# Last expert tile's contribution moved from an accumulating scatter DMA to a one-hot matmul, with a smaller reordering in the Pool queue

A Trainium2 kernel in raw Bass, reviewed for correctness before it was run.

## The reference

~~~python
import numpy as np
import jax
import jax.numpy as jnp
def _softmax(x, axis=-1):
    return jax.nn.softmax(x, axis=axis)
def _gelu(x):
    return jax.nn.gelu(x, approximate=True)
def _silu(x):
    return jax.nn.silu(x)
def _sigmoid(x):
    return jax.nn.sigmoid(x)
def _layernorm(x, axis=-1, eps=1e-05):
    m = jnp.mean(x, axis=axis, keepdims=True)
    v = jnp.var(x, axis=axis, keepdims=True)
    return (x - m) / jnp.sqrt(v + eps)
def _scatter_add(tgt, idx, src, axis=0):
    return tgt.at[idx].add(src)
def _segment_sum(src, seg, n):
    return jax.ops.segment_sum(src, seg, n)
kernel_name = 'mk_decoder_postln_d1_seqx_r8_076132'
def setup_inputs(seed: int=0):
    np.random.seed(seed)
    _w = jnp.asarray
    def _rec_inputs():
        import jax
        import jax.numpy as jnp
        _rk = jax.random.key(seed)
        x = -0.0003929 + 0.9999 * jax.random.normal(jax.random.fold_in(_rk, 1), (16, 56, 256), jnp.float32)
        _lenS = 56 - jax.random.randint(jax.random.fold_in(_rk, 7), (16,), 0, max(1, 56 // 4) + 1, jnp.int32)
        _lenS2 = 1500 - jax.random.randint(jax.random.fold_in(_rk, 8), (16,), 0, max(1, 1500 // 4) + 1, jnp.int32)
        _ctx_2048P = jax.random.normal(jax.random.fold_in(_rk, 11), (16, 16, 256), jnp.float32)
        _ctx_2048c = jax.random.dirichlet(jax.random.fold_in(_rk, 511), 0.3 * jnp.ones((16,), jnp.float32), (16, 1500))
        _ctx_2048t = jnp.einsum('bsk,bkd->bsd', _ctx_2048c, _ctx_2048P)
        _ctx_2048t = _ctx_2048t * jax.lax.rsqrt(jnp.mean(jnp.square(_ctx_2048t)) + 1e-12) * 0.953939
        ctx_2048 = -0.000514642 + 1.00011 * (_ctx_2048t + 0.3 * jax.random.normal(jax.random.fold_in(_rk, 611), (16, 1500, 256), jnp.float32))
        return (x, ctx_2048)
    x, ctx_2048 = _rec_inputs()
    def _L0_attn_setup():
        import jax, jax.numpy as jnp
        import numpy as np
        EMB = 256
        HEADS = 16
        HEAD_DIM = EMB // HEADS
        MIN_WINDOW = 64
        MAX_WINDOW = 32
        ROPE_BASE = 10000.0
        def _rotate_half(t):
            x1 = t[..., ::2]
            x2 = t[..., 1::2]
            return jnp.stack((-x2, x1), axis=-1).reshape(t.shape)
        def _rope_tables(seq_len, dtype):
            inv_freq = 1.0 / ROPE_BASE ** (jnp.arange(0, HEAD_DIM, 2, dtype=jnp.float32) / HEAD_DIM)
            pos = jnp.arange(seq_len, dtype=jnp.float32)
            freqs = jnp.outer(pos, inv_freq)
            emb = jnp.concatenate([freqs, freqs], axis=-1)
            return (jnp.cos(emb)[None, None].astype(dtype), jnp.sin(emb)[None, None].astype(dtype))
        def _forward(x, w_qkv, w_out, w_c1, w_c2):
            B, S, _ = x.shape
            scale = HEAD_DIM ** (-0.5)
            qkv = x @ w_qkv.T
            qkv = qkv.reshape(B, S, 3, HEADS, HEAD_DIM).transpose(2, 0, 3, 1, 4)
            q, k, v = (qkv[0], qkv[1], qkv[2])
            cos, sin = _rope_tables(S, x.dtype)
            q = q * cos + _rotate_half(q) * sin
            k = k * cos + _rotate_half(k) * sin
            scores = jnp.einsum('bhqd,bhkd->bhqk', q, k) * scale
            var = jnp.var(x.reshape(B, -1), axis=1, ddof=1)
            var_norm = jax.nn.sigmoid(var * 10.0 - 5.0)
            x_mean = x.mean(axis=1)
            hidden = jax.nn.silu(x_mean @ w_c1.T)
            learned = jax.nn.sigmoid(hidden @ w_c2.T)[:, 0]
            complexity = (var_norm + learned) / 2.0
            window_f = MIN_WINDOW + complexity * (MAX_WINDOW - MIN_WINDOW)
            window = window_f.mean().astype(jnp.int32)
            window = jnp.maximum(jnp.minimum(window, S), MIN_WINDOW)
            pos = jnp.arange(S)
            rel = pos[:, None] - pos[None, :]
            keep = (rel >= 0) & (rel < window)
            scores = jnp.where(keep[None, None], scores, -jnp.inf)
            attn = jax.nn.softmax(scores, axis=-1)
            out = jnp.einsum('bhqk,bhkd->bhqd', attn, v)
            out = out.transpose(0, 2, 1, 3).reshape(B, S, EMB)
            return out @ w_out.T
        key = jax.random.key(seed)
        ks = jax.random.split(key, 5)
        B, S = (2, 256)
        x = jax.random.normal(ks[0], (B, S, EMB), dtype=jnp.float32)
        w_qkv = jax.random.normal(ks[1], (3 * EMB, EMB), dtype=jnp.float32) * EMB ** (-0.5)
        w_out = jax.random.normal(ks[2], (EMB, EMB), dtype=jnp.float32) * EMB ** (-0.5)
        w_c1 = jax.random.normal(ks[3], (EMB // 4, EMB), dtype=jnp.float32) * 0.1 * EMB ** (-0.5)
        w_c2 = jax.random.normal(ks[4], (1, EMB // 4), dtype=jnp.float32) * 0.1 * (EMB // 4) ** (-0.5)
        return {'x': x, 'w_qkv': w_qkv, 'w_out': w_out, 'w_c1': w_c1, 'w_c2': w_c2}
    _L0_attn_all = _L0_attn_setup()
    _L0_attn_in = {k: v for k, v in _L0_attn_all.items() if k in ('w_qkv', 'w_out', 'w_c1', 'w_c2')}
    del _L0_attn_all
    def _L0_xattn_setup():
        import jax, jax.numpy as jnp
        import numpy as np
        NUM_HEADS = 16
        def _qdq(x):
            s = jnp.maximum(jnp.max(jnp.abs(x), axis=-1, keepdims=True) / 127.0, 1e-08)
            return jnp.clip(jnp.round(x / s), -127.0, 127.0) * s
        key = jax.random.key(seed)
        ks = jax.random.split(key, 8)
        B, N, M, D = (2, 512, 64, 256)
        w_std = 0.02
        return {'x': jax.random.normal(ks[0], (B, N, D), jnp.float32), 'cond': jax.random.normal(ks[1], (B, M, D), jnp.float32), 'wq': jax.random.normal(ks[2], (D, D), jnp.float32) * w_std, 'bq': jax.random.normal(ks[3], (D,), jnp.float32) * w_std, 'wkv': jax.random.normal(ks[4], (2 * D, D), jnp.float32) * w_std, 'bkv': jax.random.normal(ks[5], (2 * D,), jnp.float32) * w_std, 'wp': jax.random.normal(ks[6], (D, D), jnp.float32) * w_std, 'bp': jax.random.normal(ks[7], (D,), jnp.float32) * w_std}
    _L0_xattn_all = _L0_xattn_setup()
    _L0_xattn_in = {k: v for k, v in _L0_xattn_all.items() if k in ('wq', 'bq', 'wkv', 'bkv', 'wp', 'bp')}
    del _L0_xattn_all
    def _L0_ffn_setup():
        import jax, jax.numpy as jnp
        import numpy as np
        B, S, D, F, E, K = (2, 256, 256, 1024, 8, 2)
        key = jax.random.key(seed)
        k0, k1, k2, k3 = jax.random.split(key, 4)
        scale = lambda k, shape, fan_in: jax.random.normal(k, shape, jnp.float32) * fan_in ** (-0.5)
        return {'inputs': jax.random.normal(k0, (B, S, D), jnp.float32), 'gate_w': scale(k1, (D, E), D), 'gate_b': jnp.zeros((E,), jnp.float32), 'w1': scale(k2, (E, D, F), D), 'b1': jnp.zeros((E, F), jnp.float32), 'w2': scale(k3, (E, F, D), F), 'b2': jnp.zeros((E, D), jnp.float32)}
    _L0_ffn_all = _L0_ffn_setup()
    _L0_ffn_in = {k: v for k, v in _L0_ffn_all.items() if k in ('gate_w', 'gate_b', 'w1', 'b1', 'w2', 'b2')}
    del _L0_ffn_all
    return {'x': x, 'ctx_2048': ctx_2048, 'L0_attn_w_qkv': _L0_attn_in['w_qkv'], 'L0_attn_w_out': _L0_attn_in['w_out'], 'L0_attn_w_c1': _L0_attn_in['w_c1'], 'L0_attn_w_c2': _L0_attn_in['w_c2'], 'L0_xattn_wq': _L0_xattn_in['wq'], 'L0_xattn_bq': _L0_xattn_in['bq'], 'L0_xattn_wkv': _L0_xattn_in['wkv'], 'L0_xattn_bkv': _L0_xattn_in['bkv'], 'L0_xattn_wp': _L0_xattn_in['wp'], 'L0_xattn_bp': _L0_xattn_in['bp'], 'L0_ffn_gate_w': _L0_ffn_in['gate_w'], 'L0_ffn_gate_b': _L0_ffn_in['gate_b'], 'L0_ffn_w1': _L0_ffn_in['w1'], 'L0_ffn_b1': _L0_ffn_in['b1'], 'L0_ffn_w2': _L0_ffn_in['w2'], 'L0_ffn_b2': _L0_ffn_in['b2']}
def reference(x, ctx_2048, L0_attn_w_qkv, L0_attn_w_out, L0_attn_w_c1, L0_attn_w_c2, L0_xattn_wq, L0_xattn_bq, L0_xattn_wkv, L0_xattn_bkv, L0_xattn_wp, L0_xattn_bp, L0_ffn_gate_w, L0_ffn_gate_b, L0_ffn_w1, L0_ffn_b1, L0_ffn_w2, L0_ffn_b2):
    import jax
    import jax.numpy as jnp
    def _L0_attn_ref(x, w_qkv, w_out, w_c1, w_c2):
        import jax, jax.numpy as jnp
        import numpy as np
        EMB = 256
        HEADS = 16
        HEAD_DIM = EMB // HEADS
        MIN_WINDOW = 64
        MAX_WINDOW = 32
        ROPE_BASE = 10000.0
        def _rotate_half(t):
            x1 = t[..., ::2]
            x2 = t[..., 1::2]
            return jnp.stack((-x2, x1), axis=-1).reshape(t.shape)
        def _rope_tables(seq_len, dtype):
            inv_freq = 1.0 / ROPE_BASE ** (jnp.arange(0, HEAD_DIM, 2, dtype=jnp.float32) / HEAD_DIM)
            pos = jnp.arange(seq_len, dtype=jnp.float32)
            freqs = jnp.outer(pos, inv_freq)
            emb = jnp.concatenate([freqs, freqs], axis=-1)
            return (jnp.cos(emb)[None, None].astype(dtype), jnp.sin(emb)[None, None].astype(dtype))
        def _forward(x, w_qkv, w_out, w_c1, w_c2):
            B, S, _ = x.shape
            scale = HEAD_DIM ** (-0.5)
            qkv = x @ w_qkv.T
            qkv = qkv.reshape(B, S, 3, HEADS, HEAD_DIM).transpose(2, 0, 3, 1, 4)
            q, k, v = (qkv[0], qkv[1], qkv[2])
            cos, sin = _rope_tables(S, x.dtype)
            q = q * cos + _rotate_half(q) * sin
            k = k * cos + _rotate_half(k) * sin
            scores = jnp.einsum('bhqd,bhkd->bhqk', q, k) * scale
            var = jnp.var(x.reshape(B, -1), axis=1, ddof=1)
            var_norm = jax.nn.sigmoid(var * 10.0 - 5.0)
            x_mean = x.mean(axis=1)
            hidden = jax.nn.silu(x_mean @ w_c1.T)
            learned = jax.nn.sigmoid(hidden @ w_c2.T)[:, 0]
            complexity = (var_norm + learned) / 2.0
            window_f = MIN_WINDOW + complexity * (MAX_WINDOW - MIN_WINDOW)
            window = window_f.mean().astype(jnp.int32)
            window = jnp.maximum(jnp.minimum(window, S), MIN_WINDOW)
            pos = jnp.arange(S)
            rel = pos[:, None] - pos[None, :]
            keep = (rel >= 0) & (rel < window)
            scores = jnp.where(keep[None, None], scores, -jnp.inf)
            attn = jax.nn.softmax(scores, axis=-1)
            out = jnp.einsum('bhqk,bhkd->bhqd', attn, v)
            out = out.transpose(0, 2, 1, 3).reshape(B, S, EMB)
            return out @ w_out.T
        return _forward(x, w_qkv, w_out, w_c1, w_c2)
    def _L0_xattn_ref(x, cond, wq, bq, wkv, bkv, wp, bp):
        import jax, jax.numpy as jnp
        import numpy as np
        NUM_HEADS = 16
        def _qdq(x):
            s = jnp.maximum(jnp.max(jnp.abs(x), axis=-1, keepdims=True) / 127.0, 1e-08)
            return jnp.clip(jnp.round(x / s), -127.0, 127.0) * s
        B, N, C = x.shape
        M = cond.shape[1]
        H = NUM_HEADS
        Dh = C // H
        q = _qdq(x) @ _qdq(wq).T + bq
        kv = cond @ wkv.T + bkv
        k, v = jnp.split(kv, 2, axis=-1)
        q = q.reshape(B, N, H, Dh)
        k = k.reshape(B, M, H, Dh)
        v = v.reshape(B, M, H, Dh)
        scale = 1.0 / np.sqrt(Dh)
        attn = jax.nn.softmax(jnp.einsum('bnhd,bmhd->bhnm', q, k) * scale, axis=-1)
        o = jnp.einsum('bhnm,bmhd->bnhd', attn, v).reshape(B, N, C)
        out = _qdq(o) @ _qdq(wp).T + bp
        return out
    def _L0_ffn_ref(inputs, gate_w, gate_b, w1, b1, w2, b2):
        import jax, jax.numpy as jnp
        import numpy as np
        B, S, D, F, E, K = (2, 256, 256, 1024, 8, 2)
        x = inputs.reshape(-1, inputs.shape[-1])
        n = x.shape[0]
        gate_probs = jax.nn.softmax(x @ gate_w + gate_b, axis=-1)
        weights, selected = jax.lax.top_k(gate_probs, K)
        weights = weights / jnp.sum(weights, axis=-1, keepdims=True)
        comb = jnp.zeros((n, E), x.dtype).at[jnp.arange(n)[:, None], selected].set(weights)
        h = jax.nn.gelu(jnp.einsum('nd,edf->enf', x, w1) + b1[:, None, :])
        expert_out = jnp.einsum('enf,efd->end', h, w2) + b2[:, None, :]
        out = jnp.einsum('ne,end->nd', comb, expert_out)
        return out.reshape(inputs.shape[:-1] + (out.shape[-1],))
    x = _layernorm(x + _L0_attn_ref(x, L0_attn_w_qkv, L0_attn_w_out, L0_attn_w_c1, L0_attn_w_c2), axis=-1)
    x = _layernorm(x + _L0_xattn_ref(x, ctx_2048, L0_xattn_wq, L0_xattn_bq, L0_xattn_wkv, L0_xattn_bkv, L0_xattn_wp, L0_xattn_bp), axis=-1)
    x = _layernorm(x + _L0_ffn_ref(x, L0_ffn_gate_w, L0_ffn_gate_b, L0_ffn_w1, L0_ffn_b1, L0_ffn_w2, L0_ffn_b2), axis=-1)
    return x
_drawn_inputs = setup_inputs
def setup_inputs(seed=0):
    import zlib
    import numpy as np
    out = dict(_drawn_inputs(seed))
    spreads = {'L0_ffn_gate_b': (0.0, 0.1), 'L0_ffn_b1': (0.0, 0.1), 'L0_ffn_b2': (0.0, 0.1)}
    factors = {'L0_xattn_wq': 4.407, 'L0_xattn_bq': 157.537}
    for name, (base, spread) in spreads.items():
        noise = np.random.default_rng([zlib.crc32(name.encode()), seed]).standard_normal(out[name].shape)
        drawn = base * np.exp(spread * noise) if base else spread * noise
        out[name] = jnp.asarray(drawn.astype(out[name].dtype))
    for name, factor in factors.items():
        out[name] = (out[name] * factor).astype(out[name].dtype)
    return out
~~~

## The kernel before

This version passed the check below.

Parts that the change does not touch are left out, as marked.

~~~python
from contextlib import ExitStack
import math
import numpy as np
import concourse.bass as bass
from concourse import mybir
ALU = mybir.AluOpType
ACT = mybir.ActivationFunctionType
AX = mybir.AxisListType
F32 = mybir.dt.float32
F32R = mybir.dt.float32r
BF16 = mybir.dt.bfloat16
F16 = mybir.dt.float16
U32 = mybir.dt.uint32
I32 = mybir.dt.int32
B, S, D = 16, 56, 256
M = 1500
H, DH = 16, 16
E, F = 8, 1024
P = 128
CH = D // P
SP = 64
TILES = B * SP // P
HG = P // DH
PD = 2 * DH
KS = 3 * PD
KA = KS + 2
PAIRS = H // 2
QW = 2 * S
VW = DH + 1
CHUNKS, MC = 3, 500
MT = 125
TPC = MC // MT
UNITS = 4 * CHUNKS
FT = F // P
A_STEPS = 15
GT = 2 * B * S // P + E - 1
REGION = B * S // P
XT = E * REGION + GT - 2 * B * S // P
DUMP = XT * P
ROUTE = 14
EARLY = 5
XW = D + 4
EPS = 1e-5
ROUND = 12582912.0
SHIFT = 4096.0
MASKED = -1e30
BANK_S = 0
BANK_T = 3
BANK_O = 5
BANK_KV = 6
XG_BANK, H_BANK = 0, 1
Y_BANKS = (6, 5)
BANK_A = 7
W_BANKS = ((BANK_S + 1, BANK_S + 2), (BANK_T, BANK_T + 1))
def decoder_layer(nc, x_tok, x_T, ctx_T, w_qkv_T, w_out_T, wq, bq_row, w_kv_T, bk_col, bv_row, wp, bp_row,
                  gate_w, gate_b_row, w1, b1, w2, b2, rope_cos, rope_sin, head_mask, pair_mask, causal, ident, iota_row, sel,
                  before, valid, dump, iota_tiles, out):
    with ExitStack() as ctx:
        def sb(name, shape, dt=F32):
            return ctx.enter_context(nc.sbuf_tensor(name, shape, dt))[:]
        def sem(name):
            return ctx.enter_context(nc.semaphore(name))
        ps = ctx.enter_context(nc.psum_tensor("ps", [P, 8, 512], F32))
# ... lines 64 to 124 left out
        def sb(name, shape, dt=F32):
            return attention.enter_context(nc.sbuf_tensor(name, shape, dt))[:]
# ... lines 127 to 202 left out
        w_int = [spare[:, 256 * n:256 * n + 256].bitcast(BF16).rearrange("p (c n) -> p c n", c=CH) for n in (8, 9)]
        w_diag = [spare[:, 256 * n:256 * n + 256].rearrange("p (c n) -> p c n", c=CH) for n in (10, 11)]
        before32 = staging[:, CH * 2 * D:CH * 2 * D + P]
        w_am = sm[:, 0:CH, 0:2]
        w_s = sm[:, CH:2 * CH, 0:2]
        w_rs = sm[:, 2 * CH:3 * CH, 0:2]
        attention.close()
        sb = whole
        w2_sb = sb("w2_sb", [P, E, FT, D])
        sb("to_keys", [P, 496])
        w1_sb = sb("w1_sb", [P, 2, CH, F])
        xg = sb("xg", [P, 2, XW])
        xgT = sb("xgT", [P, 2, CH, P])
        y_sb = sb("y_sb", [P, 2, D])
        sb("to_values", [P, 6392])
        b2_all = sb("b2_all", [P, E, D])
        hT = sb("hT", [P, 2, FT, P])
        g_b2 = sb("g_b2", [P, 4, D])
        kv_in = sem("kv_in")
        dec_in = sem("dec_in")
        small_in = sem("small_in")
        w_nat_in = sem("w_nat_in")
        x_in = sem("x_in")
        ctx_in = [sem(f"ctx_in{k}") for k in range(2)]
        out_done = sem("out_done")
        set_dve = sem("set_dve")
        set_pe = sem("set_pe")
        set_act = sem("set_act")
        set_pool = sem("set_pool")
        ctx_hi_done = sem("ctx_hi_done")
        ctx_lo_done = sem("ctx_lo_done")
        unit_done = sem("unit_done")
        k_hi_done = sem("k_hi_done")
        unit_out = sem("unit_out")
        s_done = sem("s_done")
        max_done = sem("max_done")
        s_part = sem("s_part")
# ... lines 240 to 306 left out
        b_rstd_done = sem("b_rstd_done")
        b_x2_done = sem("b_x2_done")
        b_x2_kept = sem("b_x2_kept")
        b_tx2_done = sem("b_tx2_done")
        b_x2T_done = sem("b_x2T_done")
        b_gate_done = sem("b_gate_done")
        b_lg_done = sem("b_lg_done")
        p_dve = sem("p_dve")
        p_pe = sem("p_pe")
        p_pool = sem("p_pool")
        count_early = sem("count_early")
        w2_in = sem("w2_in")
        w2_ahead = sem("w2_ahead")
        route = sem("route")
        w1_in = [sem(f"w1_in{i}") for i in range(2)]
        xs_zeroed = sem("xs_zeroed")
        sums_set = sem("sums_set")
        sums_last = sem("sums_last")
        tail_set = sem("tail_set")
        spare_zeroed = sem("spare_zeroed")
        scattered = sem("scattered")
        scattered_last = sem("scattered_last")
        xg_in = [sem(f"xg_in{i}") for i in range(2)]
        b1_in = sem("b1_in")
        b2_in = sem("b2_in")
        added = sem("added")
        gate_step = sem("gate_step")
        gate_done = sem("gate_done")
        row_read = sem("row_read")
        tx_done = sem("tx_done")
        xgT_done = sem("xgT_done")
        m1_done = sem("m1_done")
        b1_out = sem("b1_out")
        gelu_done = sem("gelu_done")
        m2_done = sem("m2_done")
        y_ready = sem("y_ready")
        sum_in = [sem(f"sum_in{q}") for q in range(TILES // 2)]
        f_mean = sem("f_mean")
# ... lines 345 to 349 left out
        k_dram = nc.dram_tensor("k_dram", (CH + 1, P, 2, MC), F16).ap()
        xs = nc.dram_tensor("xs", (DUMP + 2 * TILES * P, XW), F32).ap()
        sums = nc.dram_tensor("sums", ((TILES + 1) * P, D), F32).ap()
# ... lines 353 to 355 left out
        FOR_KV = [(wkv_raw, w_kv_T), (bk_sb[:], bk_col), (bv_b[:], bv_row)]
        FOR_DEC = [(wqkv_sb[:], w_qkv_T), (cos_sb[:], rope_cos), (sin_sb[:], rope_sin), (id32[:], ident),
                   (hmask[:], head_mask), (pmask[:], pair_mask), (causal_sb[:], causal), (wout_sb[:], w_out_T)]
        SMALL = [(bq_b[:], bq_row), (bp_b[:], bp_row), (gw_sb[:], gate_w),
                 (gb_b[:], gate_b_row), (sel_sb[:], sel), (before32, before), (valid_sb[:], valid),
                 (dump_sb[:], dump), (iota_t[:], iota_tiles), (iota8[:], iota_row)]
        KEYS, VALUES = (0, 1), (2, 3)
        FIRST_UNITS = {0: (1,), 2: (2,), 4: (3, 4), 9: (5, 6), 12: (7,), 13: (8,)}
        W_GRID, W_INT, W_SCALED = (2, 10), (6, 17), 17
        UNIT = ((0, 0), (0, 2), (0, 1), (0, 3), (1, 2), (1, 0), (2, 0), (1, 3), (1, 1), (2, 2), (2, 3), (2, 1))
        KEY_UNITS = [u for u in range(UNITS) if UNIT[u][1] in KEYS]
        C_FREE = (9 - UNITS, 0, 4)
# ... lines 368 to 377 left out
        B_SLOTS = {5: 1, 6: 2, 9: 3, 10: 4, 11: 5, 13: 6, 14: 7, 15: 8}
        B_TAILS = {2: 0, 9: 3}
        B_TAILS_BEHIND = {2: 1, 8: 2}
        B_SLOTS_LAST = {4: 1, 5: 2, 8: 4, 9: 5, 10: 6, 11: 7, 12: 8}
        B_TAILS_LAST = {2: 0, 6: 2, 7: 3}
        B_TAILS_BEHIND_LAST = {2: 1}
        A_AT = {s: s - 1 for s in range(1, 6)} | {8: 5, 9: 6, 10: 8} | {s: s - 2 for s in range(11, 2 + A_STEPS)}
        A_AT_ACT = {s: k for s, k in A_AT.items() if k not in (4, 9)} | {6: 4, 12: 9}
        A_AT_DVE = {s: k for s, k in A_AT.items() if k not in (5, 6, 8)} | {7: 5}
# ... lines 387 to 389 left out
        def _(dve):
            V = nc.vector
# ... lines 392 to 550 left out
            def b_step(k, t):
# ... lines 552 to 559 left out
                elif k == 6:
# ... lines 561 to 572 left out
                    for i in range(2):
                        V.tensor_scalar(r_sel[:, i], iota8[:], r_idxf[:, i:i + 1], valid_sb[:], ALU.is_equal, ALU.mult).then_inc(route, 1)
                    dve.wait_ge(route, n + 6)
                    V.tensor_tensor(oh16[:], r_sel[:, 0], r_sel[:, 1], ALU.add).then_inc(route, 1)
# ... lines 577 to 623 left out
            def row_tails():
                dve.wait_ge(set_pool, 16)
                V.tensor_reduce(p_back[:, 0:1], before16[:], AX.X, ALU.add).then_inc(tail_set, 1)
                dve.wait_ge(tail_set, 1)
                V.tensor_scalar(p_back[:, 1:2], p_back[:, 0:1], -1.0, float(P), ALU.mult, ALU.add).then_inc(tail_set, 1)
                V.tensor_scalar(p_back[:, 2:3], p_back[:, 0:1], -1.0, float((TILES + 1) * P - 1), ALU.mult, ALU.add).then_inc(tail_set, 1)
                dve.wait_ge(tail_set, 3)
                V.tensor_scalar(rows_all[:, :, D], iota_t[:, 0:TILES], float(P), p_back[:, 1:2], ALU.mult, ALU.add).then_inc(tail_set, 1)
                V.tensor_copy(rows_all[:, :, D + 3], zeros[:, 0:TILES]).then_inc(tail_set, 1)
            n = [0]
# ... lines 634 to 769 left out
            V.tensor_scalar(bq_b[:], bq_b[:], DH ** -0.5, None, ALU.mult).then_inc(set_dve, 1)
            V.tensor_scalar(base8[:], iota8[:], float(REGION * P), None, ALU.mult).then_inc(set_dve, 1)
            dve.wait_ge(set_dve, W_SCALED)
            unit_step(0, 0, 6)
# ... lines 774 to 793 left out
            def gate(g):
                row, q = xg[:, g % 2], g % 4
                one = slice(q, q + 1)
                if g == EARLY:
                    dve.wait_ge(p_dve, at["late tiles known"])
                V.scalar_tensor_tensor(g_num[:, one], row[:, D + 2:D + 3], e_sum[:, g:g + 1], row[:, D + 1:D + 2],
                                       ALU.is_equal, ALU.max).then_inc(gate_step, 1)
                V.tensor_scalar(g_den[:, one], row[:, D + 1:D + 2], 1.0, None, ALU.add).then_inc(gate_step, 1)
                V.tensor_scalar(g_spare[:, one], row[:, D:D + 1], 0.5, p_back[:, 2:3], ALU.is_lt, ALU.mult).then_inc(gate_step, 1)
# ... lines 803 to 807 left out
            def y_step(g):
# ... lines 809 to 817 left out
                if g > 1:
                    dve.wait_ge(added, 16 * (g - 1))
                V.scalar_tensor_tensor(y_sb[:, g % 2], ps[:, Y_BANKS[g % 2], 0:D], g_gate[:, q:q + 1], g_b2[:, q],
                                       ALU.mult, ALU.add).then_inc(y_ready, 1)
            last = TILES - 1
            xgT_step(0)
# ... lines 824 to 831 left out
            b_tail(2, last)
            b_tail(3, last)
            xgT_step(2)
            gate(2)
            y_step(1)
            b_step(5, last)
            b_step(6, last)
            dve.wait_ge(p_pe, TILES + 1)
            b_step(7, last)
            xgT_step(3)
            gate(3)
            late_table()
            y_step(2)
            for g in range(3, GT):
                if g + 1 < GT:
                    xgT_step(g + 1)
                    gate(g + 1)
                y_step(g)
            def normalise(q):
                dve.wait_ge(f_rstd, q + 1)
                for t in (2 * q, 2 * q + 1):
                    V.tensor_scalar(o_all[:, t], acc[:, t], mv8[:, t, 0:1], sm[:, 5, t:t + 1],
                                    ALU.subtract, ALU.mult).then_inc(f_out[q], 1)
            for q in range(TILES // 2):
                two = slice(2 * q, 2 * q + 2)
                dve.wait_ge(sum_in[q], 16)
                for t in (2 * q, 2 * q + 1):
                    V.bn_stats(st8[:, t], acc[:, t]).then_inc(f_stat, 1)
                for t in (2 * q, 2 * q + 1):
                    dve.wait_ge(f_stat, 2 * q + t + 1)
                    V.bn_aggr(mv8[:, t], st8[:, t]).then_inc(f_stat, 1)
                dve.wait_ge(f_stat, 4 * q + 4)
                V.tensor_scalar(sm[:, 4, two], mv8[:, two, 1], EPS, None, ALU.add).then_inc(f_var, 1)
                if q % 2 == 0:
                    V.tensor_scalar(sm[:, 6, two], mv8[:, two, 0], -1.0, None, ALU.mult).then_inc(f_mean, 1)
                if q == 2:
                    normalise(1)
            normalise(3)
        @block.sync
        def _(sp):
            for dst, src in FOR_KV:
                sp.dma_start(dst, src[:]).then_inc(kv_in, 16)
            def load_x(t, first=False):
                if not first:
                    sp.wait_ge(a_y_done, t)
# ... lines 877 to 918 left out
            def keep_x2(t, kept):
                sp.wait_ge(b_x2_kept, kept)
                sp.dma_start(sums_tiles[bass.ds(t, 1)].rearrange("a p n -> (a p) n"),
                             acc[:, bass.ds(t, 1)].rearrange("p a n -> p (a n)")).then_inc(sums_set, 16)
            def two_batches(it, first=False, last=False):
                for j in range(2):
# ... lines 925 to 957 left out
            def load_xg(g):
                rows = bass.ds(sp.value_load(r_tab[0:1, g:g + 1], min_val=0, max_val=XT - 1), 1)
                if g >= 2:
                    sp.wait_ge(row_read, g - 1)
                sp.dma_start(xg[:, g % 2], xs_tiles[rows].rearrange("a p n -> (a p) n")).then_inc(xg_in[g % 2], 16)
            sp.wait_ge(st_done, CHUNKS * PAIRS * (B - 1))
            sp.wait_ge(p_dve, at["early tiles known"])
            sp.wait_ge(scattered, 16 * 2 * (TILES - 1))
            load_xg(0)
            load_xg(1)
            load_w1(0)
            load_w1(1)
            sp.wait_ge(pv_done, PAIRS * (B - 1))
            sp.wait_ge(qbd_done, 2 * B)
            sp.dma_start(b2_all[:], b2.unsqueeze(0).to_broadcast([P, E, D])).then_inc(b2_in, 16)
            for g in range(2, EARLY):
                load_xg(g)
                load_w1(g)
            sp.wait_ge(b_x2_kept, TILES)
            sp.dma_start(sums_tiles[TILES - 1], acc[:, TILES - 1]).then_inc(sums_last, 16)
            sp.wait_ge(p_dve, at["late tiles known"])
            sp.wait_ge(spare_zeroed, 16)
            sp.wait_ge(scattered_last, 16 * 2)
            for g in range(EARLY, GT):
                load_xg(g)
                load_w1(g)
            sp.wait_ge(added, 16 * GT)
            for q in range(TILES // 2):
                sp.dma_start(acc[:, 2 * q:2 * q + 2], sums_tiles[2 * q:2 * q + 2].rearrange("t p n -> p t n")).then_inc(sum_in[q], 16)
            out_rows = out.rearrange("(t j) p n -> j p t n", j=2)
            for q in range(TILES // 2):
                two = slice(2 * q, 2 * q + 2)
                sp.wait_ge(f_out[q], 2)
                for j in range(2):
                    sp.dma_start(out_rows[j, :, two], o_all[SP * j:SP * j + S, two]).then_inc(out_done, 16)
            sp.wait_ge(out_done, 16 * TILES)
        @block.gpsimd
        def _(pool):
            nc.gpsimd.memset(ones[:], 1.0).then_inc(set_pool, 1)
            nc.gpsimd.memset(neg_half[:], -0.5).then_inc(set_pool, 1)
            nc.gpsimd.memset(a_vb[:], 0.0).then_inc(set_pool, 1)
            nc.gpsimd.memset(ones16[:], 1.0).then_inc(set_pool, 1)
            nc.gpsimd.memset(zeros[:], 0.0).then_inc(set_pool, 1)
            nc.gpsimd.memset(ohsum[:], 0.0).then_inc(set_pool, 1)
            nc.gpsimd.memset(euler[:], math.e).then_inc(set_pool, 1)
# ... lines 1003 to 1009 left out
            nc.gpsimd.memset(v_sb[:, 0, :, :, DH:VW], 1.0).then_inc(set_pool, 1)
            def ctx_lo_step(b, j, c, first=False):
                if not first:
                    pool.wait_ge(unit_done, UNITS * b + C_FREE[c])
# ... lines 1014 to 1035 left out
            def qbd_step(t, j, h, first=False):
# ... lines 1037 to 1040 left out
                nc.gpsimd.tensor_tensor(
                    qbd[0:KS, j, 4 * h:4 * h + 4],
                    q_st[:, 4 * h:4 * h + 4, SP * j:SP * j + S].unsqueeze(2).to_broadcast([KS, 4, 2, S]),
                    pmask[:].unsqueeze(1).unsqueeze(3).to_broadcast([KS, 4, 2, S]), ALU.mult).then_inc(qbd_done, 1)
            ctx_lo_step(0, 0, 1, True)
            pool.wait_ge(dec_in, 16 * len(FOR_DEC))
            nc.gpsimd.tensor_copy(id16[:], id32[:]).then_inc(set_pool, 1)
            nc.gpsimd.tensor_copy(id_f16[:], id32[:, 0:QW]).then_inc(set_pool, 1)
            kbd_step(0, (1,))
            pool.wait_ge(small_in, 16 * len(SMALL))
            nc.gpsimd.tensor_copy(before16[:], before32).then_inc(set_pool, 1)
            ctx_lo_step(0, 0, 2)
            rstd_step(0)
            qbd_step(0, 0, 0, True)
            ctx_lo_step(1, 1, 0)
            qbd_step(0, 0, 1, True)
            for h in range(2):
# ... lines 1058 to 1060 left out
            def iteration(it, t_before):
                ctx_lo_step(2 * it + 1, 1, 1)
                if it > 1:
                    scatter(it - 2)
                if it > 0:
                    pool.wait_ge(b_oq_done, it)
                kbd_step(it + 1)
                ctx_lo_step(2 * it + 1, 1, 2)
                ctx_lo_step(2 * it + 2, 0, 0)
                if t_before is not None:
                    b_rstd_step(t_before)
                ctx_lo_step(2 * it + 2, 0, 1)
                rstd_step(it + 1)
                ctx_lo_step(2 * it + 2, 0, 2)
                qbd_step(it + 1, 0, 0)
                ctx_lo_step(2 * it + 3, 1, 0)
                qbd_step(it + 1, 0, 1)
                for h in range(2):
# ... lines 1079 to 1086 left out
                pool.wait_ge(b_x2_kept, t + 1)
                for k in range(2):
                    nc.gpsimd.indirect_dma_start(
                        out=xs, out_offset=bass.IndirectOffsetOnAxis(ap=slot_scatter[:, t, k:k + 1], axis=0),
                        in_=rows_all[:, t], in_offset=None).then_inc(scattered if t < TILES - 1 else scattered_last, 16)
            def add(g):
                pool.wait_ge(row_read, g + 1)
                pool.wait_ge(y_ready, g + 1)
                if g > 0:
                    pool.wait_ge(added, 16 * g)
                nc.gpsimd.indirect_dma_start(
                    out=sums, out_offset=bass.IndirectOffsetOnAxis(ap=g_token[:, g % 4:g % 4 + 1], axis=0),
                    in_=y_sb[:, g % 2], in_offset=None, compute_op=ALU.add).then_inc(added, 16)
            iteration(0, None)
            for it in range(1, TILES - 1):
                iteration(it, it - 1)
            ctx_lo_step(B - 1, 1, 1)
            scatter(TILES - 3)
            pool.wait_ge(a_qlo_done, 2 * TILES)
            pool.wait_ge(a_x1_kept, TILES)
            for e in range(E // 2):
                nc.gpsimd.dma_start(w2_sb[:, e], w2[e]).then_inc(w2_ahead, 16)
            ctx_lo_step(B - 1, 1, 2)
            b_rstd_step(TILES - 2)
            scatter(TILES - 2)
            pool.wait_ge(sums_set, 16 * TILES)
            add(0)
            b_rstd_step(TILES - 1)
            add(1)
            scatter(TILES - 1)
            pool.wait_ge(sums_last, 16)
            for g in range(2, GT):
                add(g)
            for q in range(TILES // 2):
                two = slice(2 * q, 2 * q + 2)
                pool.wait_ge(f_var, q + 1)
                nc.gpsimd.tensor_tensor(sm[:, 5, two], sm[:, 4, two], neg_half[:, 0:2], ALU.pow).then_inc(f_rstd, 1)
        @block.scalar
        def _(act):
            def copy(dst, src):
                return nc.scalar.copy(dst, src)
            def weights_step(n):
                act.wait_ge(set_pe, 2 * n + 2)
                copy((wqqT, wpqT)[n][:], ps[:, W_BANKS[n][0]].bitcast(BF16)[:, 0:CH * D].rearrange("p (c n) -> p c n", c=CH)).then_inc(set_act, 1)
                act.wait_ge(set_pe, 2 * n + 3)
                copy((swq_b, swp_b)[n][:], ps[:, W_BANKS[n][1], 0:D]).then_inc(set_act, 1)
            def k_hi_step(b, u):
                c, g = UNIT[u]
                i = key_place(b % 2, c, g)
                if key_turn(b, c, g) > 0:
                    act.wait_ge(k_in[i], 48 * key_turn(b, c, g))
                act.wait_ge(unit_done, UNITS * b + u + 1)
                nc.scalar.activation(k_two[:, i, 0], ps[:, BANK_KV, 0:MC], ACT.Identity,
                                     bias=bk_sb[:, g:g + 1]).then_inc(k_hi_done, 1)
            def v_step(b, par, u):
                c, g = UNIT[u]
                m = TPC * c + 2 * (g - 2)
                act.wait_ge(unit_done, UNITS * b + u + 1)
                copy(v_sb[0:MT, par, m:m + 2, :, 0:DH],
                     ps[0:MT, BANK_KV].rearrange("p (t h d) -> p t h d", t=2, h=H)).then_inc(unit_out, 1)
            def units(b_next, par, us):
# ... lines 1148 to 1152 left out
            def row_step(b, par, p):
                act.wait_ge(row_done, PAIRS * b + p + 1)
                copy(qbd[KS:KA, par, p].rearrange("p h s -> p (h s)"),
                     ps[KS:KA, BANK_T + CHUNKS * p % 2, TPC * QW:TPC * QW + S].bitcast(F16)).then_inc(row_out, 1)
            def exp_step(b, p, g):
                n = CHUNKS * p + g
                act.wait_ge(st_done, CHUNKS * PAIRS * b + n + 1)
                nc.scalar.activation(pT[0:MT, (PAIRS * b + p) % 3, TPC * g:TPC * g + TPC],
                                     ps[0:MT, BANK_T + n % 2, 0:TPC * QW].rearrange("p (t n) -> p t n", t=TPC),
                                     ACT.Exp).then_inc(exp_done, 1)
            def oT_step(b, half):
                act.wait_ge(pv_done, PAIRS * b + 4 * half + 4)
                copy(oT_sb[:, b % 2, 4 * half:4 * half + 4], ps[:, BANK_O, 0:4 * QW].rearrange("p (c n) -> p c n", c=4)).then_inc(oT_done, 1)
            def a_step(k, t):
                if k == 1:
                    act.wait_ge(a_v_done, t + 1)
                    for j in range(2):
                        for hp in range(2):
                            src = ps[SP * j:SP * j + SP, BANK_A, 0:D].rearrange("p (r h d) -> p r h d", r=PAIRS, h=2)
                            copy(a_vb[SP * hp:SP * hp + SP, :, j, DH * hp:DH * hp + DH], src[:, :, hp]).then_inc(a_vb_done, 1)
                elif k == 2:
                    act.wait_ge(a_tqk_done, t + 1)
                    copy(a_qkT, ps[:, home(k, t)].rearrange("p (c n) -> p c n", c=4)).then_inc(a_qkT_done, 1)
                elif k == 4:
                    act.wait_ge(a_sub_done, t + 1)
                    nc.scalar.activation(a_p, a_p, ACT.Exp).then_inc(a_exp_done, 1)
                elif k in (5, 6):
                    act.wait_ge(a_tp_done, 2 * t + k - 4)
                    copy(a_pT[:, 4 * (k - 5):4 * (k - 5) + 4], ps[:, home(k, t)].rearrange("p (c n) -> p c n", c=4)).then_inc(a_pT_done, 1)
                elif k == 8:
                    act.wait_ge(a_to_done, t + 1)
                    copy(a_oT, ps[:, BANK_A, 0:D].rearrange("p (c n) -> p c n", c=CH)).then_inc(a_oT_done, 1)
                elif k == 9:
                    act.wait_ge(a_x1_done, t + 1)
                    copy(x1_all[:, bass.ds(t, 1)].rearrange("p a n -> p (a n)"), a_x1).then_inc(a_x1_kept, 1)
                elif k == 11:
                    act.wait_ge(a_txq_done, t + 1)
                    copy(a_xqT[:], ps[:, BANK_A].bitcast(BF16)[:, 0:D].rearrange("p (c n) -> p c n", c=CH)).then_inc(a_xqT_done, 1)
                elif k in (13, 14):
                    h = k - 13
                    act.wait_ge(a_tq_done, 2 * t + h + 1)
                    copy(q_st[:, 4 * h:4 * h + 4], ps[0:KS, BANK_A].rearrange("p (r n) -> p r n", r=4)).then_inc(a_qhi_done, 1)
            def b_step(k, t):
                if k == 1:
                    act.wait_ge(b_toq_done, t + 1)
                    copy(b_oqT, ps[:, BANK_A].bitcast(BF16)[:, 0:D].rearrange("p (c n) -> p c n", c=CH)).then_inc(b_oqT_done, 1)
                elif k == 4:
                    act.wait_ge(b_tx2_done, t + 1)
                    copy(b_x2T, ps[:, BANK_A, 0:D].rearrange("p (c n) -> p c n", c=CH)).then_inc(b_x2T_done, 1)
                    copy(acc[:, bass.ds(t, 1)].rearrange("p a n -> p (a n)"), b_x2).then_inc(b_x2_kept, 1)
            def first_exp(half):
                hs = slice(HG * half, HG * half + HG)
                p = a_p.rearrange("p (h s) -> p h s", h=H)[:, hs]
                act.wait_ge((h0_sub, a_sub_done)[half], 1)
                nc.scalar.activation(p, p, ACT.Exp).then_inc((h0_exp, a_exp_done)[half], 1)
            def batch(b, j, t_next, units_on, t_before):
                for slot in range(1, PAIRS + 1):
# ... lines 1210 to 1232 left out
                    if even:
                        units(b + 1, 1 - j, us[1:])
            act.wait_ge(set_pool, 2)
            nc.scalar.activation(warm[:], neg_half[:, 0:1], ACT.Exp)
            act.wait_ge(kv_in, 16 * len(FOR_KV))
            units(0, 0, (0,))
            for k in range(A_STEPS):
# ... lines 1240 to 1250 left out
            weights_step(1)
            copy(b1_col[:].rearrange("p e f -> p (e f)"), ps[:, W_BANKS[1][1], D:D + E * FT]).then_inc(b1_out, 1)
            units(0, 0, (9,))
            batch(0, 0, 1, True, None)
# ... lines 1255 to 1261 left out
            oT_step(B - 1, 1)
            act.wait_ge(b1_out, 1)
            nc.scalar.activation(warm[:], b1_col[:, 0, 0:1], ACT.Gelu_apprx_tanh)
            def gelu_half(g, i):
                par = g % 2
                if i == 0:
                    act.wait_ge(p_dve, at["early tiles known"] if g < EARLY else at["late tiles known"])
                e = act.value_load(e_tab[0:1, g:g + 1], min_val=0, max_val=E - 1)
                if g >= 2:
                    act.wait_ge(m2_done, g - 1)
                act.wait_ge(m1_done, 2 * g + i + 1)
                for q in range(4):
                    last = nc.scalar.activation(hT[:, par, 4 * i + q], ps[:, H_BANK + 2 * par + i, P * q:P * q + P],
                                                ACT.Gelu_apprx_tanh,
                                                bias=b1_col[:, bass.ds(e, 1), 4 * i + q:4 * i + q + 1].rearrange("p a n -> p (a n)"))
                last.then_inc(gelu_done, 1)
            gelu_half(0, 0)
            gelu_half(0, 1)
            b_step(1, TILES - 1)
            gelu_half(1, 0)
            gelu_half(1, 1)
            b_step(4, TILES - 1)
            for g in range(2, GT):
                gelu_half(g, 0)
                gelu_half(g, 1)
            for q in (0, 2):
                act.wait_ge(f_mean, q // 2 + 1)
                act.wait_ge(f_rstd, q + 1)
                for t in (2 * q, 2 * q + 1):
                    nc.scalar.activation(o_all[:, t], acc[:, t], ACT.Identity, bias=sm[:, 6, t:t + 1]).then_inc(f_centre, 1)
                for t in (2 * q, 2 * q + 1):
                    act.wait_ge(f_centre, t + 1 - q)
                    nc.scalar.activation(o_all[:, t], o_all[:, t], ACT.Copy, scale=sm[:, 5, t:t + 1]).then_inc(f_out[q], 1)
        @block.tensor
        def _(pe):
            mm = nc.tensor.matmul
            def transpose(dst, src, n):
                return nc.tensor.transpose(dst, src, (id16 if src.dtype == BF16 else id32)[0:n, 0:n])
            def weights_step(n):
                pe.wait_ge(set_pool, 15)
                if n == 1:
                    pe.wait_ge(set_act, 2)
# ... lines 1304 to 1310 left out
                if n == 1:
                    pe.wait_ge(b1_in, 16)
                    transpose(ps[:, W_BANKS[1][1], D:D + E * FT], b1_nat[:], E * FT)
                mm(ps[:, W_BANKS[n][1], 0:D], ones[:], w_diag[n].rearrange("p c n -> p (c n)"), start=True, stop=True).then_inc(set_pe, 1)
            SPLIT = ((0, 0), (0, 1), (1, 0))
            def unit(b, j, u, first=False):
# ... lines 1317 to 1322 left out
                if g < 2:
                    for i, (x, w) in enumerate(SPLIT):
                        for k in range(CH):
                            last = mm(ps[:, BANK_KV, 0:MC], ws[w][:, k, P * g:P * g + P], cs[x][:, place, k, :],
                                      start=(i == 0 and k == 0), stop=(i == 2 and k == CH - 1))
                else:
                    for m in range(2):
                        a = MT * (2 * (g - 2) + m)
                        for i, (x, w) in enumerate(SPLIT):
                            for k in range(CH):
                                last = mm(ps[0:MT, BANK_KV, D * m:D * m + D], cs[x][:, place, k, a:a + MT], ws[w][:, k, D:2 * D],
                                          start=(i == 0 and k == 0), stop=(i == 2 and k == CH - 1))
                last.then_inc(unit_done, 1)
            def scores(b, j, p, first=False):
# ... lines 1337 to 1345 left out
                for c in range(CHUNKS):
                    last = mm(ps[0:QW, BANK_S + c, 0:MC], qbd[0:KS, j, p].rearrange("p h s -> p (h s)"),
                              k_st[0:KS, j, p, MC * c:MC * c + MC], start=True, stop=True)
                last.then_inc(s_done, 1)
# ... lines 1350 to 1405 left out
            def a_step(k, t, first=False):
                A = ps[:, home(k, t)]
# ... lines 1408 to 1481 left out
            def b_step(k, t, beside=False):
                A = ps[:, BANK_A]
# ... lines 1484 to 1526 left out
            def batch(b, j, t_next, units_on, t_before):
                for slot in range(1, PAIRS + 1):
# ... lines 1529 to 1557 left out
                    else:
# ... lines 1559 to 1567 left out
                        if t_next is None and PAIRS * j + slot == 11:
                            mm(ps[:, BANK_KV, 0:E], ones16[:], oh16[:], start=True, stop=False)
                            mm(ps[:, BANK_KV, 0:E], ones16[:], ohsum[:], start=False, stop=True).then_inc(count_early, 1)
                    scores_T(b, j, p, 2)
            pe.wait_ge(set_dve, 2)
# ... lines 1573 to 1599 left out
            def tx(g):
# ... lines 1601 to 1605 left out
                for c in range(CH):
                    last = transpose(ps[:, XG_BANK, P * c:P * c + P], xg[:, g % 2, P * c:P * c + P], P)
                last.then_inc(tx_done, 1)
            def m1_half(g, i):
# ... lines 1610 to 1614 left out
                for q in range(4):
                    f = 4 * i + q
                    for c in range(CH):
                        last = mm(ps[:, H_BANK + 2 * par + i, P * q:P * q + P],
                                  w1_sb[:, par, c, P * f:P * f + P], xgT[:, par, c],
                                  start=(c == 0), stop=(c == CH - 1))
# ... lines 1621 to 1624 left out
            def m2(g):
# ... lines 1626 to 1631 left out
                if g >= 2:
                    pe.wait_ge(y_ready, g - 1)
                for f in range(FT):
                    if f % 4 == 0:
                        pe.wait_ge(gelu_done, 2 * g + f // 4 + 1)
                    last = mm(ps[:, Y_BANKS[g % 2], 0:D], hT[:, g % 2, f],
                              w2_sb[:, bass.ds(e, 1), f].rearrange("p a n -> p (a n)"), start=(f == 0), stop=(f == FT - 1))
                last.then_inc(m2_done, 1)
# ... lines 1640 to 1650 left out
            b_step(2, last_tile)
            m1_half(1, 1)
            tx(2)
            m2(1)
            b_step(4, last_tile)
            m1_half(2, 0)
            b_step(5, last_tile)
            m1_half(2, 1)
            b_step(7, last_tile)
            mm(ps[:, BANK_A, E:2 * E], ones16[:], oh16[:], start=True, stop=False)
            mm(ps[:, BANK_A, E:2 * E], ones16[:], ohsum[:], start=False, stop=True).then_inc(p_pe, 1)
            tx(3)
            m2(2)
            m1(3)
            tx(4)
            m2(3)
            m1(4)
            pe.wait_ge(p_dve, at["late tiles known"])
            for g in range(EARLY, GT):
                tx(g)
                m2(g - 1)
                m1(g)
            m2(GT - 1)
def dump_rows():
    row, tile, choice = np.ogrid[0:P, 0:TILES, 0:2]
    return np.where(row % SP < S, 0, DUMP + (choice * TILES + tile) * P + row).astype(np.float32)
def tables():
    pos = (np.arange(P) % SP).astype(np.float32)
    inv = (1.0 / 10000.0 ** (np.arange(0, DH, 2, dtype=np.float32) / DH)).astype(np.float32)
    freqs = np.outer(pos, inv).astype(np.float32)
    emb = np.concatenate([freqs, freqs], axis=-1)
    cos, sin = np.cos(emb).astype(np.float32), np.sin(emb).astype(np.float32)
    sin_pair = np.stack([-sin[:, 0::2], sin[:, 1::2]], axis=1)
    head = (np.arange(P)[:, None] // DH == np.arange(HG)[None, :]).astype(np.float32) * np.float32(DH ** -0.5)
    pair = (np.arange(KS)[:, None] % PD // DH == np.arange(2)[None, :]).astype(np.float32)
    causal = np.where(np.arange(SP)[None, :] <= (np.arange(P) % SP)[:, None], 0.0, MASKED).astype(np.float32)
    return {"rope_cos": cos, "rope_sin": np.ascontiguousarray(sin_pair), "head_mask": head, "pair_mask": pair, "causal": causal,
            "ident": np.eye(P, dtype=np.float32), "sel": np.tile(np.eye(32, dtype=np.float32), (P // 32, 1)),
            "before": np.triu(np.ones((P, P), np.float32), 1),
            "valid": (np.arange(P) % SP < S).astype(np.float32).reshape(P, 1), "dump": dump_rows(),
            "iota_tiles": np.ascontiguousarray(np.broadcast_to(np.arange(GT, dtype=np.float32), (P, GT))),
            "iota_row": np.ascontiguousarray(np.broadcast_to(np.arange(E, dtype=np.float32), (P, E)))}
def kernel(x, ctx_2048, L0_attn_w_qkv, L0_attn_w_out, L0_attn_w_c1, L0_attn_w_c2, L0_xattn_wq, L0_xattn_bq,
# ... lines 1694 to 1720 left out
    args = {k: nc.dram_tensor(k, v.shape, mybir.dt.from_np(v.dtype), kind="ExternalInput").ap() for k, v in arrays.items()}
    out = nc.dram_tensor("out", (B, S, D), F32, kind="ExternalOutput").ap()
# ... lines 1723 to 1726 left out
~~~

## The change

The final tile's `add(GT - 1)` put a serial accumulate DMA between the last expert result and the closing layer norm. The change builds a row of token numbers by matmul from `before16` and compares it with the token column of the last `xg` tile to get `token_hot`. PE then multiplies the one-hot tiles by `y_sb`, so each token tile's share lands in PSUM and DVE adds it to `acc`. SP can load `sums` one add earlier, and the last `ctx_lo_step` now precedes the early w2 loads on Pool.

~~~diff
--- before.py
+++ after.py
@@ -217,8 +217,10 @@
         sb("to_values", [P, 6392])
         b2_all = sb("b2_all", [P, E, D])
         hT = sb("hT", [P, 2, FT, P])
         g_b2 = sb("g_b2", [P, 4, D])
+        token_row = sb("token_row", [P, P])
+        token_hot = sb("token_hot", [P, TILES, P])
         kv_in = sem("kv_in")
         dec_in = sem("dec_in")
         small_in = sem("small_in")
         w_nat_in = sem("w_nat_in")
@@ -321,8 +323,13 @@
         w1_in = [sem(f"w1_in{i}") for i in range(2)]
         xs_zeroed = sem("xs_zeroed")
         sums_set = sem("sums_set")
         sums_last = sem("sums_last")
+        row_made = sem("row_made")
+        row_kept = sem("row_kept")
+        hot_made = sem("hot_made")
+        hot_done = sem("hot_done")
+        f_sum = sem("f_sum")
         tail_set = sem("tail_set")
         spare_zeroed = sem("spare_zeroed")
         scattered = sem("scattered")
         scattered_last = sem("scattered_last")
@@ -846,16 +853,25 @@
                 if g + 1 < GT:
                     xgT_step(g + 1)
                     gate(g + 1)
                 y_step(g)
+                if g == GT - 2:
+                    dve.wait_ge(row_kept, 1)
+                    for t in range(TILES):
+                        V.tensor_scalar(token_hot[:, t], token_row[:], float(P * t + 1), xg[:, (GT - 1) % 2, D:D + 1],
+                                        ALU.add, ALU.is_equal).then_inc(hot_made, 1)
             def normalise(q):
                 dve.wait_ge(f_rstd, q + 1)
                 for t in (2 * q, 2 * q + 1):
                     V.tensor_scalar(o_all[:, t], acc[:, t], mv8[:, t, 0:1], sm[:, 5, t:t + 1],
                                     ALU.subtract, ALU.mult).then_inc(f_out[q], 1)
             for q in range(TILES // 2):
                 two = slice(2 * q, 2 * q + 2)
                 dve.wait_ge(sum_in[q], 16)
+                dve.wait_ge(hot_done, 2 * q + 2)
+                V.tensor_tensor(acc[:, two], ps[:, H_BANK + q].rearrange("p (t n) -> p t n", t=2), acc[:, two],
+                                ALU.add).then_inc(f_sum, 1)
+                dve.wait_ge(f_sum, q + 1)
                 for t in (2 * q, 2 * q + 1):
                     V.bn_stats(st8[:, t], acc[:, t]).then_inc(f_stat, 1)
                 for t in (2 * q, 2 * q + 1):
                     dve.wait_ge(f_stat, 2 * q + t + 1)
@@ -980,9 +996,9 @@
             sp.wait_ge(scattered_last, 16 * 2)
             for g in range(EARLY, GT):
                 load_xg(g)
                 load_w1(g)
-            sp.wait_ge(added, 16 * GT)
+            sp.wait_ge(added, 16 * (GT - 1))
             for q in range(TILES // 2):
                 sp.dma_start(acc[:, 2 * q:2 * q + 2], sums_tiles[2 * q:2 * q + 2].rearrange("t p n -> p t n")).then_inc(sum_in[q], 16)
             out_rows = out.rearrange("(t j) p n -> j p t n", j=2)
             for q in range(TILES // 2):
@@ -1101,22 +1117,22 @@
             for it in range(1, TILES - 1):
                 iteration(it, it - 1)
             ctx_lo_step(B - 1, 1, 1)
             scatter(TILES - 3)
+            ctx_lo_step(B - 1, 1, 2)
             pool.wait_ge(a_qlo_done, 2 * TILES)
             pool.wait_ge(a_x1_kept, TILES)
             for e in range(E // 2):
                 nc.gpsimd.dma_start(w2_sb[:, e], w2[e]).then_inc(w2_ahead, 16)
-            ctx_lo_step(B - 1, 1, 2)
             b_rstd_step(TILES - 2)
             scatter(TILES - 2)
             pool.wait_ge(sums_set, 16 * TILES)
             add(0)
             b_rstd_step(TILES - 1)
             add(1)
             scatter(TILES - 1)
             pool.wait_ge(sums_last, 16)
-            for g in range(2, GT):
+            for g in range(2, GT - 1):
                 add(g)
             for q in range(TILES // 2):
                 two = slice(2 * q, 2 * q + 2)
                 pool.wait_ge(f_var, q + 1)
@@ -1281,8 +1297,11 @@
             gelu_half(1, 0)
             gelu_half(1, 1)
             b_step(4, TILES - 1)
             for g in range(2, GT):
+                if g == EARLY + 1:
+                    act.wait_ge(row_made, 1)
+                    copy(token_row[:], ps[:, BANK_O, 0:P]).then_inc(row_kept, 1)
                 gelu_half(g, 0)
                 gelu_half(g, 1)
             for q in (0, 2):
                 act.wait_ge(f_mean, q // 2 + 1)
@@ -1665,13 +1684,19 @@
             tx(4)
             m2(3)
             m1(4)
             pe.wait_ge(p_dve, at["late tiles known"])
+            mm(ps[:, BANK_O, 0:P], ones16[:], before16[:], start=True, stop=True).then_inc(row_made, 1)
             for g in range(EARLY, GT):
                 tx(g)
                 m2(g - 1)
                 m1(g)
             m2(GT - 1)
+            pe.wait_ge(y_ready, GT)
+            for t in range(TILES):
+                pe.wait_ge(hot_made, t + 1)
+                mm(ps[:, H_BANK + t // 2, D * (t % 2):D * (t % 2) + D], token_hot[:, t], y_sb[:, (GT - 1) % 2],
+                   start=True, stop=True).then_inc(hot_done, 1)
 def dump_rows():
     row, tile, choice = np.ogrid[0:P, 0:TILES, 0:2]
     return np.where(row % SP < S, 0, DUMP + (choice * TILES + tile) * P + row).astype(np.float32)
 def tables():
~~~

## The check

The check is the build for the chip, then a run in the instruction-level simulator with its race detector on. The run must end, and the outputs must be finite and agree with the reference within bounds. The ways it can end:

A. it passes
B. a data race: two accesses to the same memory (SBUF, PSUM or DRAM) that nothing orders, a PSUM bank conflict among them
C. a semaphore race: a wait that different increments can meet, or an increment or clear that is not ordered with a wait and can change what the wait sees
D. deadlock or hang: instructions wait on each other for ever, whether the build finds the cycle, the simulator stops, or the run times out
E. NaN or inf turns up in an output or on the way
F. wrong values: finite, but they differ from the reference by more than the check allows
G. a read of memory that was never written or still holds another tile's data, or an access out of bounds
H. the build refuses the kernel: no space, an operand or instruction that the hardware rules do not allow, or a check of the builder such as low-precision accumulation
I. the chip stops the program with an error

## The review, before the run

**Bank 5, the riskiest place.** The new row matmul is `mm(ps[:, BANK_O, 0:P], ones16[:], before16[:], ...)` with `BANK_O = 5`. The expert phase already uses that bank: `Y_BANKS = (6, 5)`, so every odd `m2(g)` writes `ps[:, 5, 0:D]`. Columns 0:128 overlap.

*Before the row matmul.* PE runs `m2(3)` into bank 5, then `m1(4)`, then waits for "late tiles known", then writes the row. The reader of `m2(3)` is DVE's `y_step(3)`.
- `late_table()` stands before `y_step(2)` on DVE, so that wait does not cover `y_step(3)`.
- `m1(4)` needs `xgT_step(4)`, which DVE also issues before `y_step(3)`.
- The `y_ready` wait in `m2(3)` is for 2, which covers only tiles 0 and 1.

Nothing shown orders the row write after the DVE read. Timing may hide this one, since `m1(4)` is long.

*After the row matmul.* ACT copies the row at `g == EARLY + 1`, that is g = 6, after both halves of `gelu_half(5, ...)`. PE's next bank-5 writer is `m2(5)`, in PE's g = 6 trip.
- It waits `y_ready >= 4`.
- It waits `gelu_done >= 11` for f = 0 and `>= 12` for f = 4. ACT meets both before it reaches the copy.
- `row_kept` is awaited only by DVE, near g = GT - 2. PE never waits for it.

So `m2(5)` may overwrite columns 0:256 while ACT is still in `gelu_half(5, 1)`. Its last four f steps are released just as ACT starts the copy: an unordered PE write and ACT read of one bank. The Trainium skill's PSUM page calls two engines on one bank and quadrant at once a collision, without hardware arbitration. Undetected, it would fill `token_row` with partial expert sums and lose the last tile's share. The omitted head of `m2` cannot help: the new semaphores appear only in the shown changes, and `gelu_done >= 13`, which ACT gives only after the copy, needs `m1(6)`, which stands behind `m2(5)` on PE.

**One-hot numerics, safe.** Column n of `before` sums to n, so `token_row` should hold n. `rows_all[:, :, D]` is 128t + p + 1, matching `float(P * t + 1)` plus n. Empty slots hold 0 and never match.

**`xg` reuse, safe.** Tile 20 sits in `xg[:, 0]`. The one-hot build follows `xgT_step(20)` and `gate(20)`, and no later load replaces it.

**`y_sb[:, 0]`, safe.** `y_step(20)` waits `added >= 304`, so `add(18)` has finished reading. PE waits `y_ready >= 21` before the one-hot matmuls.

**H banks 1 to 4, safe.** `y_ready = 21` implies `m2(20)` and therefore all gelu reads. Each bank takes two disjoint 256-column outputs, each a single started matmul, and the second start clears bits without erasing data. DVE waits `hot_done >= 2q + 2`, so both writes are done before its read.

**Counts, safe.** `hot_made` reaches 8 and PE waits for 1 to 8. `hot_done` reaches 8 and the last wait is 8. Pool now issues adds 0 to 19, and SP waits 16 * 20. `f_sum` rises once per q and is awaited as q + 1.

**Accumulator addition, safe.** It has one PSUM input and one SBUF input, both F32 and [128, 2, 256]. `f_sum` orders it before `bn_stats`, and the ACT reads come later through `f_rstd`.

**Pool reordering, probably safe.** `ctx_lo_step(B - 1, 1, 2)` needs `unit_done >= 184`. It is now ahead of the w2 loads, and no producer of those units appears to need w2.

**SBUF space, uncertain but likely fine.** The new tensors take 512 + 4096 bytes per partition after `g_b2`. The listed overlay totals about 137 KiB with them; the persistent tensors are not shown. They are written only after the late table, when attention storage should be dead.

**Least trust:** the life of `ps[:, BANK_O, 0:P]` between `row_made` and `row_kept`.

A 3%, B 87%, C 1%, D 2%, E 1%, F 3%, G 1%, H 2%, I 0%.
Forecast: B.

## The result

The version failed with a data race.

~~~text
PsumBankConflict: PSUM bank conflict (core 0): PE WRITE(ps) and the earlier DVE READ(ps) both use PSUM bank 5, partitions 0-31, and nothing orders them: the earlier instruction is DVE instruction #1128 and engine PE is only synchronized with DVE instructions through #1120. Two engines may not access one 2048-byte PSUM bank within the same 32-partition quadrant at the same time, reads included and whether or not their bytes overlap (here partitions 0-127 on DVE and 0-127 on PE): the bank is one single-ported RAM per partition and the hardware does not arbitrate. On trn2 the NEFF runs to completion and NRT reports TRAINIUM_NC_ERROR_TYPE_PSUM_COLLISION (NRT_EXEC_COMPLETED_WITH_ERR, code 1004), a colliding read can return corrupted data and a colliding Activation or DVE write is mostly dropped; measured for every pairing of a PE write, an Activation read or write and a DVE read or write in one block, clean across quadrants and across banks. Order the two with a semaphore wait, or put them on different banks. (neuron-cc's scheduler fences such pairs, in a pass concourse does not run; Tile serializes the accesses to each PSUM bank.)
Prior Instruction I-2447 : DVE TensorScalarPtr wait:S[added]>=32 out=[dt.float32@y_sb_set+256:[[512, 128], [1, 256]]] in=[dt.float32@ps_set+2560:[[4096, 128], [1, 256]], dt.float32@g_gate_set+3:[[4, 128], [1, 1]], dt.float32@g_b2_set+768:[[1024, 128], [1, 256]]] op0=AluOpType.mult reverse0=False op1=AluOpType.add reverse1=False apply_transpose=False is_tensor_scalar_addr=False is_scalar_tensor_tensor=True is_tensor_tensor_scan=False negate_second_output=False  update:S[y_ready]++1
Current Instruction I-18244 :  PE Matmult wait:S[p_dve]>=31 out=[dt.float32@ps_set+2560:[[4096, 128], [1, 128]]] in=[dt.bfloat16@before16_set:[[128, 128], [1, 128]], dt.bfloat16@ones16_set:[[128, 128], [1, 128]]] start_tensor_calc=True stop_tensor_calc=True tile_size=(128, 128) tile_position=(0, 0)  update:S[row_made]++1
~~~

## The repair

A later version passed the same check. Against the failing version:

~~~diff
--- before.py
+++ after.py
@@ -1292,19 +1292,19 @@
                                                 bias=b1_col[:, bass.ds(e, 1), 4 * i + q:4 * i + q + 1].rearrange("p a n -> p (a n)"))
                 last.then_inc(gelu_done, 1)
             gelu_half(0, 0)
             gelu_half(0, 1)
             b_step(1, TILES - 1)
             gelu_half(1, 0)
             gelu_half(1, 1)
             b_step(4, TILES - 1)
             for g in range(2, GT):
-                if g == EARLY + 1:
+                if g == EARLY:
                     act.wait_ge(row_made, 1)
                     copy(token_row[:], ps[:, BANK_O, 0:P]).then_inc(row_kept, 1)
                 gelu_half(g, 0)
                 gelu_half(g, 1)
             for q in (0, 2):
                 act.wait_ge(f_mean, q // 2 + 1)
                 act.wait_ge(f_rstd, q + 1)
                 for t in (2 * q, 2 * q + 1):
                     nc.scalar.activation(o_all[:, t], acc[:, t], ACT.Identity, bias=sm[:, 6, t:t + 1]).then_inc(f_centre, 1)
@@ -1679,22 +1679,24 @@
             mm(ps[:, BANK_A, E:2 * E], ones16[:], oh16[:], start=True, stop=False)
             mm(ps[:, BANK_A, E:2 * E], ones16[:], ohsum[:], start=False, stop=True).then_inc(p_pe, 1)
             tx(3)
             m2(2)
             m1(3)
             tx(4)
             m2(3)
             m1(4)
             pe.wait_ge(p_dve, at["late tiles known"])
-            mm(ps[:, BANK_O, 0:P], ones16[:], before16[:], start=True, stop=True).then_inc(row_made, 1)
             for g in range(EARLY, GT):
                 tx(g)
                 m2(g - 1)
+                if g == EARLY:
+                    pe.wait_ge(y_ready, EARLY - 1)
+                    mm(ps[:, BANK_O, 0:P], ones16[:], before16[:], start=True, stop=True).then_inc(row_made, 1)
                 m1(g)
             m2(GT - 1)
             pe.wait_ge(y_ready, GT)
             for t in range(TILES):
                 pe.wait_ge(hot_made, t + 1)
                 mm(ps[:, H_BANK + t // 2, D * (t % 2):D * (t % 2) + D], token_hot[:, t], y_sb[:, (GT - 1) % 2],
                    start=True, stop=True).then_inc(hot_done, 1)
 def dump_rows():
     row, tile, choice = np.ogrid[0:P, 0:TILES, 0:2]
~~~

## Which parts matter

Each of these was run through the same check:

- only the part of the repair at lines 1301 to 1301 (from `if g == EARLY + 1:`) of the failing version: failed with a data race, as before
- only the part of the repair at lines 1688 to 1688 (from `mm(ps[:, BANK_O, 0:P], ones16[:], before16[:], start=True, stop=True).`) of the failing version: deadlocked ("DeadlockException: Deadlock detected! / simulate(): machine quiescent with 6 timeline(s) still parked — deadlock: /   core 0 I-19951: parked on SemWait { wait: SyncWait { sync_type: semaphore, id: 228, ant_name: Some("m1_done"), wait_mode: sem_ge_imm, wait_value: Some(16), wait_reg: None }, receive_overhead_ns: 0 }")
- only the part of the repair at lines 1692 to 1692 (from `m1(g)`) of the failing version: failed with a data race, as before
- the repair without its part at lines 1688 to 1688 (from `mm(ps[:, BANK_O, 0:P], ones16[:], before16[:], start=True, stop=True).`) of the failing version: failed with a data race, as before
- the repair without its part at lines 1692 to 1692 (from `m1(g)`) of the failing version: deadlocked ("DeadlockException: Deadlock detected! / simulate(): machine quiescent with 6 timeline(s) still parked — deadlock: /   core 0 I-19947: parked on SemWait { wait: SyncWait { sync_type: semaphore, id: 228, ant_name: Some("m1_done"), wait_mode: sem_ge_imm, wait_value: Some(14), wait_reg: None }, receive_overhead_ns: 0 }")

## Why

**The fault.** The failing version puts this line in PE's stream, before the `for g in range(EARLY, GT)` loop:

`mm(ps[:, BANK_O, 0:P], ones16[:], before16[:], start=True, stop=True).then_inc(row_made, 1)`

`BANK_O` is 5. `Y_BANKS = (6, 5)`, so bank 5 is also where every odd `m2(g)` leaves its result for DVE's `y_step(g)`.

**Which read it met.** The tool's earlier instruction reads `ps_set+2560`, which is 5 × 512. It uses `g_gate_set+3`, so g % 4 = 3. It waits `added>=32`, and `y_step` waits `16 * (g - 1)`, so g = 3. It is the read in `y_step(3)` of what `m2(3)` wrote.

**Why nothing orders the two.** PE runs `m2(3)`, `m1(4)`, the wait for "late tiles known" (`p_dve` at 31 in the message) and then the row matmul.
- DVE signals that table in `late_table()`, ahead of `y_step(2)`, so the wait covers neither `y_step(2)` nor `y_step(3)`.
- The `y_ready` wait in `m2(3)` is for 2, which covers `y_step(0)` and `y_step(1)`.
- `m1(4)` uses `xgT` of tile 4. DVE makes it in the g = 3 trip, before `gate(4)` and `y_step(3)`.

PE therefore knows DVE's progress only to a point before `y_step(3)`. The message agrees: the read is #1128 and PE is synchronized through #1120. That #1120 is `xgT_step(4)` fits the order, but its number is not printed.

**What cures it.** Two parts work together. The old `mm` line is removed, and the same `mm` is put into the g = 5 trip after `m2(4)`, behind `pe.wait_ge(y_ready, EARLY - 1)`. That value is 4, so `y_step(0)` to `y_step(3)` have ended. This is a real ordering between the read and the write.

The runs confirm that both are needed. With the old `mm` still in place, all three mixtures failed with a data race, as before. With it removed and not put back, both mixtures deadlocked.

**The deadlocks.** With only the removal, ACT stops at `act.wait_ge(row_made, 1)` in its g = 6 trip, which no instruction can satisfy. `gelu_done` stays at 12. In its g = 7 trip PE reaches `m2(6)`, which waits for 13, so `m1(7)` behind it never runs. `m1_done` stays at 14, and the printed wait for 16 cannot be met. When the copy is moved to g = 5 as well, every number falls by one tile, and the printed wait is for 14. Which engine holds that printed wait is not shown.

**The copy's new trip.** The change from `EARLY + 1` to `EARLY` on ACT concerns the other end of the row's life. At g = 6 the copy stands behind `gelu_half(5, 1)`. The next writer of bank 5 is `m2(5)` in PE's g = 6 trip. It waits `y_ready` at 4, which DVE gives, and `gelu_done` at 11 and 12, and ACT gives both `gelu_done` counts before the copy. PE never waits on `row_kept`.

At g = 5 the copy precedes `gelu_half(5, 0)`, which brings `gelu_done` to 11, so the first matmul of `m2(5)` waits behind it. By the code this closes a second unordered pair. The repair without this part was not run, so no run shows that second conflict.

**Not involved.** The repair leaves the one-hot build, the closing matmuls, the `f_sum` addition, the shortened `added` counts and the Pool reordering as they were, and the repaired version passes with them.

## On a chip

Yes, if the accesses overlap: the Trainium skill's PSUM page says the hardware does not arbitrate two engines on one bank and quadrant, the run ends with status 1004, and a colliding read mostly gets wrong data. A row matmul that ran before the read would also replace columns 0:128 of tile 3's expert result with token numbers. Nothing shown tells whether they would overlap in time, because `m1(4)` lies between `m2(3)` and the row matmul.

## The review in hindsight

The forecast was right, and the deciding step was comparing `BANK_O = 5` with `Y_BANKS = (6, 5)` and then checking each wait PE had made against `y_step(3)`. The review named the exact pair the tool reported: the row matmul against the read of `m2(3)`'s result.

Its flaw is in the ranking. It set this pair aside with "Timing may hide this one, since `m1(4)` is long" and gave the least trust to the span "between `row_made` and `row_kept`". The detector objected because "nothing orders them", with PE synchronized only through #1120, so a long `m1(4)` gave no cover. The review had already shown that no wait covers `y_step(3)`, and that was enough to put this pair first.

The second conflict it described, `m2(5)` against ACT's copy, holds up by the code, and the repair moves that copy. No run isolates it.

## What to carry to other kernels

When a new matmul borrows a PSUM bank that a loop already uses, find the last reader before it and the next writer after it, and name the wait that orders each. An increment in an engine's stream says nothing of what that engine issues after it, so a "table ready" signal covers no later read in that stream. Long work between two accesses is not an order: the race detector here reported a pair with a whole `m1` between them. When a producer is moved, move it as one edit, since adding the new copy without removing the old still raced and removing without adding deadlocked.
